# First full kernel for a one-layer ViT tower: patch embedding, causal attention and spiking feed-forward, software-pipelined over image pairs with hand-placed semaphores

A Trainium2 kernel in raw Bass, reviewed for correctness before it was run.

## The reference

~~~python
import numpy as np
import jax
import jax.numpy as jnp
def _softmax(x, axis=-1):
    return jax.nn.softmax(x, axis=axis)
def _gelu(x):
    return jax.nn.gelu(x, approximate=True)
def _silu(x):
    return jax.nn.silu(x)
def _sigmoid(x):
    return jax.nn.sigmoid(x)
def _layernorm(x, axis=-1, eps=1e-05):
    m = jnp.mean(x, axis=axis, keepdims=True)
    v = jnp.var(x, axis=axis, keepdims=True)
    return (x - m) / jnp.sqrt(v + eps)
def _scatter_add(tgt, idx, src, axis=0):
    return tgt.at[idx].add(src)
def _segment_sum(src, seg, n):
    return jax.ops.segment_sum(src, seg, n)
kernel_name = 'mk_vit_tower_cls_d1_tok_img1024_r4_a12e31'
def setup_inputs(seed: int=0):
    np.random.seed(seed)
    _w = jnp.asarray
    def _rec_inputs():
        import jax
        import jax.numpy as jnp
        _rk = jax.random.key(seed)
        x = -0.000356955 + 1 * jax.random.normal(jax.random.fold_in(_rk, 1), (64, 3, 224, 224), jnp.float32)
        cls_tok = 0.02 * jax.random.normal(jax.random.fold_in(_rk, 5), (1, 1, 256), jnp.float32)
        return (x, cls_tok)
    x, cls_tok = _rec_inputs()
    def _L0_tok_setup():
        import jax, jax.numpy as jnp
        import numpy as np
        PATCH = 16
        EMBED = 256
        key = jax.random.key(seed)
        kx, kw = jax.random.split(key, 2)
        x = jax.random.normal(kx, (128, 3, 224, 224), dtype=jnp.float32)
        in_feat = PATCH * PATCH * 3
        W = jax.random.normal(kw, (EMBED, in_feat), dtype=jnp.float32) * 0.02
        b = jnp.zeros((EMBED,), dtype=jnp.float32)
        return {'x': x, 'W': W, 'b': b}
    _L0_tok_all = _L0_tok_setup()
    _L0_tok_in = {k: v for k, v in _L0_tok_all.items() if k in ('W', 'b')}
    del _L0_tok_all
    def _L0_attn_setup():
        import jax, jax.numpy as jnp
        import numpy as np
        N_HEADS = 16
        EPS = 1e-06
        key = jax.random.key(seed)
        ks = jax.random.split(key, 5)
        B, N, D, H = (4, 512, 256, N_HEADS)
        x = jax.random.normal(ks[0], (B, N, D), dtype=jnp.float32)
        Wq = jax.random.normal(ks[1], (D, D), dtype=jnp.float32) * D ** (-0.5)
        Wk = jax.random.normal(ks[2], (D, D), dtype=jnp.float32) * D ** (-0.5)
        Wv = jax.random.normal(ks[3], (D, D), dtype=jnp.float32) * D ** (-0.5)
        Wo = jax.random.normal(ks[4], (D, D), dtype=jnp.float32) * D ** (-0.5)
        q_scale = jnp.ones((H,), dtype=jnp.float32)
        k_scale = jnp.ones((H,), dtype=jnp.float32)
        return {'x': x, 'Wq': Wq, 'Wk': Wk, 'Wv': Wv, 'Wo': Wo, 'q_scale': q_scale, 'k_scale': k_scale}
    _L0_attn_all = _L0_attn_setup()
    _L0_attn_in = {k: v for k, v in _L0_attn_all.items() if k in ('Wq', 'Wk', 'Wv', 'Wo', 'q_scale', 'k_scale')}
    del _L0_attn_all
    def _L0_ffn_setup():
        import jax, jax.numpy as jnp
        import numpy as np
        import math
        BETA = 0.9
        THRESHOLD = 1.0
        NUM_STEPS = 5
        ALPHA = 2.0
        @jax.custom_vjp
        def spike_fn(u):
            return (u > 0).astype(u.dtype)
        def _spike_fwd(u):
            return (spike_fn(u), u)
        def _spike_bwd(u, g):
            s = jnp.pi / 2.0 * ALPHA * u
            return (g * (ALPHA / 2.0) / (1.0 + s * s),)
        spike_fn.defvjp(_spike_fwd, _spike_bwd)
        key = jax.random.key(seed)
        k1, k2, k3 = jax.random.split(key, 3)
        n_embd = 256
        x = jax.random.normal(k1, (4, 512, n_embd), dtype=jnp.float32)
        W_fc = jax.random.normal(k2, (4 * n_embd, n_embd), dtype=jnp.float32) / math.sqrt(n_embd)
        W_proj = jax.random.normal(k3, (n_embd, 4 * n_embd), dtype=jnp.float32) / math.sqrt(4 * n_embd)
        return {'x': x, 'W_fc': W_fc, 'W_proj': W_proj}
    _L0_ffn_all = _L0_ffn_setup()
    _L0_ffn_in = {k: v for k, v in _L0_ffn_all.items() if k in ('W_fc', 'W_proj')}
    del _L0_ffn_all
    return {'x': x, 'cls_tok': cls_tok, 'L0_tok_W': _L0_tok_in['W'], 'L0_tok_b': _L0_tok_in['b'], 'L0_attn_Wq': _L0_attn_in['Wq'], 'L0_attn_Wk': _L0_attn_in['Wk'], 'L0_attn_Wv': _L0_attn_in['Wv'], 'L0_attn_Wo': _L0_attn_in['Wo'], 'L0_attn_q_scale': _L0_attn_in['q_scale'], 'L0_attn_k_scale': _L0_attn_in['k_scale'], 'L0_ffn_W_fc': _L0_ffn_in['W_fc'], 'L0_ffn_W_proj': _L0_ffn_in['W_proj']}
def reference(x, cls_tok, L0_tok_W, L0_tok_b, L0_attn_Wq, L0_attn_Wk, L0_attn_Wv, L0_attn_Wo, L0_attn_q_scale, L0_attn_k_scale, L0_ffn_W_fc, L0_ffn_W_proj):
    import jax
    import jax.numpy as jnp
    def _L0_tok_ref(x, W, b):
        import jax, jax.numpy as jnp
        import numpy as np
        PATCH = 16
        EMBED = 256
        p = PATCH
        B, C, H, Wd = x.shape
        gh, gw = (H // p, Wd // p)
        patches = x.reshape(B, C, gh, p, gw, p).transpose(0, 1, 2, 4, 3, 5)
        patches = patches.reshape(B, gh * gw, p * p * C)
        return jnp.einsum('bnk,ek->bne', patches, W) + b
    def _L0_attn_ref(x, Wq, Wk, Wv, Wo, q_scale, k_scale):
        import jax, jax.numpy as jnp
        import numpy as np
        N_HEADS = 16
        EPS = 1e-06
        B, N, D = x.shape
        H = N_HEADS
        hd = D // H
        q = jax.nn.silu(x @ Wq.T)
        k = jax.nn.silu(x @ Wk.T)
        v = jax.nn.silu(x @ Wv.T)
        q = q.reshape(B, N, H, hd).transpose(0, 2, 1, 3)
        k = k.reshape(B, N, H, hd).transpose(0, 2, 1, 3)
        v = v.reshape(B, N, H, hd).transpose(0, 2, 1, 3)
        r_q = jnp.linalg.norm(q, axis=-1, keepdims=True)
        r_k = jnp.linalg.norm(k, axis=-1, keepdims=True)
        q_dir = q / (r_q + EPS)
        k_dir = k / (r_k + EPS)
        scores = jnp.einsum('bhnd,bhmd->bhnm', q_dir, k_dir)
        sq = q_scale[None, :, None, None]
        sk = k_scale[None, :, None, None]
        scores = scores * (r_q * sq) * (jnp.swapaxes(r_k, -2, -1) * sk)
        mask = jnp.tril(jnp.ones((N, N), dtype=bool))
        scores = jnp.where(mask, scores, -jnp.inf)
        probs = jax.nn.softmax(scores, axis=-1)
        out = jnp.einsum('bhnm,bhmd->bhnd', probs, v)
        out = out.transpose(0, 2, 1, 3).reshape(B, N, D)
        return out @ Wo.T
    def _L0_ffn_ref(x, W_fc, W_proj):
        import jax, jax.numpy as jnp
        import numpy as np
        import math
        BETA = 0.9
        THRESHOLD = 1.0
        NUM_STEPS = 5
        ALPHA = 2.0
        @jax.custom_vjp
        def spike_fn(u):
            return (u > 0).astype(u.dtype)
        def _spike_fwd(u):
            return (spike_fn(u), u)
        def _spike_bwd(u, g):
            s = jnp.pi / 2.0 * ALPHA * u
            return (g * (ALPHA / 2.0) / (1.0 + s * s),)
        spike_fn.defvjp(_spike_fwd, _spike_bwd)
        h = jnp.square(jax.nn.relu(jnp.einsum('bsd,fd->bsf', x, W_fc)))
        y = jnp.einsum('bsf,df->bsd', h, W_proj)
        def step(mem, _):
            reset = jax.lax.stop_gradient(spike_fn(mem - THRESHOLD))
            mem_new = BETA * mem + y - reset * THRESHOLD
            spk = spike_fn(mem_new - THRESHOLD)
            return (mem_new, spk)
        mem0 = jnp.zeros_like(y)
        _, spks = jax.lax.scan(step, mem0, None, length=NUM_STEPS)
        return jnp.sum(spks, axis=0) / NUM_STEPS
    h = _L0_tok_ref(x, L0_tok_W, L0_tok_b)
    h = jnp.concatenate([jnp.broadcast_to(cls_tok, (h.shape[0], 1, h.shape[2])), h], axis=1)
    h = h + _L0_attn_ref(_layernorm(h, axis=-1), L0_attn_Wq, L0_attn_Wk, L0_attn_Wv, L0_attn_Wo, L0_attn_q_scale, L0_attn_k_scale)
    h = h + _L0_ffn_ref(_layernorm(h, axis=-1), L0_ffn_W_fc, L0_ffn_W_proj)
    return h
_drawn_inputs = setup_inputs
def setup_inputs(seed=0):
    import zlib
    import numpy as np
    out = dict(_drawn_inputs(seed))
    spreads = {'L0_tok_b': (0.0, 0.1), 'L0_attn_q_scale': (1.0, 0.2), 'L0_attn_k_scale': (1.0, 0.2)}
    factors = {}
    for name, (base, spread) in spreads.items():
        noise = np.random.default_rng([zlib.crc32(name.encode()), seed]).standard_normal(out[name].shape)
        drawn = base * np.exp(spread * noise) if base else spread * noise
        out[name] = jnp.asarray(drawn.astype(out[name].dtype))
    for name, factor in factors.items():
        out[name] = (out[name] * factor).astype(out[name].dtype)
    return out
~~~

## The kernel

A first version; none has passed the check yet.

The kernel runs 64 images as 32 pairs through patch embedding, layer norm, 16-head norm-gated causal attention and a feed-forward block whose output is a spike count. One global list, `ORDER`, interleaves up to four pairs, and every engine walks its own share of that list with counted semaphores. Scores use three-way bf16 splits stacked into 96 contraction rows, with the row maximum carried in three more rows. Probabilities are split into two fp16 parts and values into three bf16 parts, and the spike scan is replaced by five exact thresholds, so the result stays close to fp32.

~~~python
from contextlib import ExitStack
import numpy as np
import concourse.bass as bass
from concourse import mybir
F32 = mybir.dt.float32
F32R = mybir.dt.float32r
BF16 = mybir.dt.bfloat16
F16 = mybir.dt.float16
I32 = mybir.dt.int32
ALU = mybir.AluOpType
ACT = mybir.ActivationFunctionType
AX = mybir.AxisListType
IMAGES = 64
PAIRS = IMAGES // 2
PATCHES = 196
TOK = PATCHES + 1
T2 = 2 * TOK
D = 256
KIN = 768
HEADS = 16
HD = D // HEADS
FF = 4 * D
P = 128
KC, DC, FC = KIN // P, D // P, FF // P
TAIL = TOK - P
ROWS = (P, TAIL)
VW = 50
NEG = -1e30
LN_EPS = 1e-5
NORM_EPS = 1e-6
RSQRT_SEED = float(0x5F3759DF)
Q_PARTS = (0, 0, 1, 1, 0, 2)
K_PARTS = (0, 1, 0, 1, 2, 0)
KROWS = HD * len(Q_PARTS)
STEPS, BETA, THRESHOLD = 5, 0.9, 1.0
USE_A = {("embed", 0): (0, 0), ("embed", 1): (1, 0), ("turn", 0): (0, 1), ("turn", 1): (1, 1),
         ("back", 0): (0, 2), ("back", 1): (1, 2), ("qk", 0): (0, 3), ("qk", 1): (1, 3),
         ("qk", 2): (0, 4), ("qk", 3): (1, 4), ("norm", 0): (0, 5), ("v", 0): (1, 5), ("v", 1): (0, 6),
         ("v", 2): (1, 6), ("v", 3): (0, 7), ("g", 0): (1, 7), ("g", 1): (0, 8), ("g", 2): (1, 8), ("g", 3): (0, 9)}
N_A = (10, 9)
USE_C = {("wo", 0): (0, 0), ("wo", 1): (1, 0), ("turn", 0): (0, 1), ("turn", 1): (1, 1),
         ("back", 0): (0, 2), ("back", 1): (1, 2), ("ffn2", 0): (0, 7), ("ffn2", 1): (1, 7)}
USE_C.update({("ffn1", f): (f % 2, 3 + f // 2) for f in range(FC)})
N_C = (8, 8)
N_S = 2 * (HEADS + 1)
N_ST = 2 * HEADS
def spike_thresholds():
    f = np.float32
    def count(y):
        mem, n = f(0), 0
        for _ in range(STEPS):
            mem = f(f(f(BETA) * mem) + y) - f(mem - f(THRESHOLD) > 0)
            n += int(mem - f(THRESHOLD) > 0)
        return n
    out = []
    for want in range(1, STEPS + 1):
        lo, hi = int(f(0.01).view(np.int32)), int(f(2.0).view(np.int32))
        while hi - lo > 1:
            mid = (lo + hi) // 2
            if count(np.int32(mid).view(np.float32)) >= want:
                hi = mid
            else:
                lo = mid
        out.append(float(np.int32(lo).view(np.float32)))
    return out
def attention_head(s, behind):
    n = s - 4 - behind
    lag = 0
    if n < 0:
        n, lag = n + 2 * HEADS, -1
    return (1, lag - 1, n) if n < HEADS else (0, lag, n - HEADS)
def order():
    fill = {s: [] for s in range(2 * HEADS)}
    def put(slot, step, k, lag):
        fill[slot].append((step, k, lag))
    put(0, "embed_mm", 0, 1)
    put(3, "embed_out", 0, 1)
    put(3, "embed_mm", 1, 1)
    put(6, "embed_out", 1, 1)
    put(7, "turn1_mm", 0, 1)
    put(7, "turn1_mm", 1, 1)
    put(8, "stats1", 0, 1)
    put(8, "rstd1", 0, 1)
    put(10, "apply1", 0, 1)
    put(10, "back1_mm", 0, 1)
    put(10, "back1_mm", 1, 1)
    put(11, "back1_out", 0, 1)
    put(11, "back1_out", 1, 1)
    for c in range(4):
        put(11 + c, "qk_mm", c, 1)
        put(12 + c, "silu_qk", c, 1)
        put(13 + c, "square", c, 1)
    put(16, "norm_mm", 0, 1)
    put(17, "norm_out", 0, 1)
    for t in range(4):
        put(17 + t // 2, "v_mm", t, 1)
        put(18 + t // 2, "silu_v", t, 1)
        put(22 + t // 2, "split_v", t, 1)
    put(23, "gate", 0, 1)
    for c in range(4):
        put(24 + c // 2, "g_mm", c, 1)
        put(25 + c // 2, "q_hat", c, 1)
        put(26 + c // 2, "split_q", c, 1)
    put(28, "restack", 0, 1)
    for f in range(FC):
        put(5 + f + (f > 3), "ffn1_mm", f, -2)
        put(6 + f + (f > 3), "ffn1_out", f, -2)
    put(16, "ffn2_mm", 0, -2)
    put(20, "ffn2_mm", 1, -2)
    put(22, "spikes", 0, -2)
    put(8, "ot_mm", 0, -1)
    put(9, "ot_out", 0, -1)
    put(25, "ot_mm", 1, -1)
    put(26, "ot_out", 1, -1)
    put(27, "wo_mm", 0, -1)
    put(27, "wo_mm", 1, -1)
    put(28, "wo_out", 0, -1)
    put(28, "wo_out", 1, -1)
    put(29, "turn2_mm", 0, -1)
    put(29, "turn2_mm", 1, -1)
    put(30, "stats2", 0, -1)
    put(30, "rstd2", 0, -1)
    put(31, "apply2", 0, -1)
    put(31, "back2_mm", 0, -1)
    put(31, "back2_mm", 1, -1)
    put(1, "back2_out", 0, -2)
    put(1, "back2_out", 1, -2)
    put(29, "keep_h", 0, 0)
    out = []
    for s in range(2 * HEADS):
        if s == 0:
            out += [("max_mm", 1, -1), ("max_out", 1, -1)]
        if s == HEADS:
            out += [("max_mm", 0, 0), ("max_out", 0, 0)]
        out.append(("score", s, 0))
        for step, behind in (("st", 0), ("p", 1), ("pv", 2), ("o", 3)):
            img, lag, h = attention_head(s, behind)
            out.append((step, img * HEADS + h, lag))
        out += fill[s]
    return out
ORDER = order()
LOOP_FROM = 3
def program(nc, x_t, w_tok, b_tok, cls, w_qk, w_v, w_o, w_fc, w_proj, q_scale, k_scale,
            eye, row_mask, key_mask, head_rows, head_cols, out_t):
    thresholds = spike_thresholds()
    with ExitStack() as ctx:
        def sb(name, shape, dt=F32):
            return ctx.enter_context(nc.sbuf_tensor(name, shape, dt))
        def psum(name):
            return ctx.enter_context(nc.psum_tensor(name, [P, 512], F32))
        def sem(name):
            return ctx.enter_context(nc.semaphore(name))
        wtok = sb("wtok", [P, KC, D])
        btok = sb("btok", [P, DC])
        clsT = sb("clsT", [P, DC])
        wqk = sb("wqk", [P, DC, 2 * D])
        wv = sb("wv", [P, DC, D])
        wo = sb("wo", [P, DC, D])
        wfc = sb("wfc", [P, DC, FF])
        wproj = sb("wproj", [P, FC, D])
        qsc = sb("qsc", [P, DC])
        ksc = sb("ksc", [P, DC])
        sc = sb("sc", [P, 4])
        eyef = sb("eyef", [P, P])
        eyeb = sb("eyeb", [P, P], BF16)
        rowmask = sb("rowmask", [P, P + TOK])
        keymask = sb("keymask", [P, P], BF16)
        hrows = sb("hrows", [P, 4, P], F32R)
        hcols = sb("hcols", [2 * HEADS, 4, P], F32R)
        x_sb = sb("x_sb", [P, KC, 2 * PATCHES])
        hA = [sb(f"hA{b}", [P, DC, 2, TOK]) for b in range(2)]
        hC = sb("hC", [P, DC, T2])
        st1 = sb("st1", [P, 4, 6])
        mv1 = sb("mv1", [P, 4, 2])
        nw1 = sb("nw1", [P, 3, 4])
        nt = sb("nt", [P, 4, D])
        lnT = sb("lnT", [P, DC, T2])
        th = sb("th", [P, 4, T2])
        s2 = sb("s2", [P, 4, T2])
        sq = sb("sq", [P, 4, T2], F32R)
        r2 = sb("r2", [2 * HEADS, T2])
        nwr = sb("nwr", [2 * HEADS, 2, T2])
        g_sb = sb("g_sb", [2 * HEADS, T2], F32R)
        parts = [sb(f"part{j}", [P, 4, T2], BF16) for j in range(3)]
        tv = sb("tv", [P, 4, D])
        v2 = sb("v2", [P, 4, D])
        qst = [sb(f"qst{b}", [KROWS + 3, HEADS, T2], BF16) for b in range(2)]
        kst = [sb(f"kst{b}", [KROWS + 3, HEADS * T2 + 64], BF16) for b in range(2)]
        vst = [sb(f"vst{b}", [P, 4, HEADS, VW], BF16) for b in range(2)]
        mx = sb("mx", [P, 2, 2, HEADS])
        mr = sb("mr", [HEADS, TOK])
        mp = sb("mp", [HEADS, 3, TOK], BF16)
        p32 = sb("p32", [P, 2, TOK + TAIL])
        p1 = sb("p1", [P, 2, TOK + TAIL], F16)
        p2 = sb("p2", [P, 2, TOK + TAIL], F16)
        rd = sb("rd", [P, 4, HEADS])
        ot = sb("ot", [P, 4, HEADS, HD])
        oT = sb("oT", [P, DC, 2, TOK])
        h1 = sb("h1", [P, DC, T2])
        st2 = sb("st2", [P, 4, 6])
        mv2 = sb("mv2", [P, 4, 2])
        nw2 = sb("nw2", [P, 3, 4])
        l2T = sb("l2T", [P, DC, T2])
        rr = sb("rr", [P, 2, T2])
        hs = sb("hs", [P, FC, T2])
        cn = sb("cn", [P, DC, T2])
        hrowsf = hs[:, 0:4, 0:P]
        hcolsf = hs[0:2 * HEADS, 4:8, 0:P]
        keymaskf = hs[:, 0, P:2 * P]
        bankA = [psum("bankA0"), psum("bankA1")]
        bankC = [psum("bankC0"), psum("bankC1")]
        bankS, bankST, bankO, bankX = psum("bankS"), psum("bankST"), psum("bankO"), psum("bankX")
        fullA, freeA = [sem("fullA0"), sem("fullA1")], [sem("freeA0"), sem("freeA1")]
        fullC, freeC = [sem("fullC0"), sem("fullC1")], [sem("freeC0"), sem("freeC1")]
        fullS, freeS = sem("fullS"), sem("freeS")
        fullST, freeST = sem("fullST"), sem("freeST")
        freeO = sem("freeO")
        fullX, freeX = sem("fullX"), sem("freeX")
        s_w = sem("weights_in")
        s_const = sem("constants_ready")
        s_x = sem("x_in")
        s_hc = sem("h_kept")
        s_bn1, s_ag1, s_ln1 = sem("bn_stats_1"), sem("bn_aggr_1"), sem("rstd_1_steps")
        s_bn2, s_ag2, s_ln2 = sem("bn_stats_2"), sem("bn_aggr_2"), sem("rstd_2_steps")
        s_th, s_sq = sem("tanh_qk"), sem("squares")
        s_rn, s_rec = sem("norm_steps"), sem("norm_reciprocal")
        s_q1, s_r1, s_q2, s_q3 = sem("qk_part1"), sem("qk_rest"), sem("qk_part2"), sem("qk_part3")
        s_tv, s_v1, s_rv, s_v2, s_v3 = sem("tanh_v"), sem("v_part1"), sem("v_rest"), sem("v_part2"), sem("v_part3")
        s_stack = sem("stack_in")
        s_m1, s_m2, s_m3, s_mrow = sem("max_part1"), sem("max_part2"), sem("max_part3"), sem("max_rows_in")
        s_p1, s_p2, s_pv = sem("p_part1"), sem("p_part2"), sem("pv_done")
        s_ot = sem("heads_divided")
        s_hs = sem("ffn_hidden")
        s_cn, s_ow, s_out = sem("count_steps"), sem("out_ready"), sem("out_stored")
        block = ctx.enter_context(nc.Block())
        def need(eng, s, value):
            if isinstance(value, int) and value <= 0:
                return
            eng.wait_ge(s, value)
        def need_alone(eng, s, value):
            need(eng, s, value)
            eng.nop(nofuse=True)
        def run(eng, mine):
            def peeled(i):
                for step, k, lag in ORDER:
                    if step in mine and 0 <= i + lag < PAIRS:
                        mine[step](i + lag, (i + lag) % 2, k)
            for i in range(-1, LOOP_FROM):
                peeled(i)
            with eng.Fori(LOOP_FROM, PAIRS - 2, 2) as i:
                for u in range(2):
                    for step, k, lag in ORDER:
                        if step in mine:
                            mine[step](i + (u + lag), (LOOP_FROM + u + lag) % 2, k)
            for i in range(PAIRS - 1, PAIRS + 2):
                peeled(i)
        @block.sync
        def _(sp):
            loads = [(wtok[:, :, :], w_tok), (btok[:, :], b_tok), (clsT[:, :], cls), (eyef[:, :], eye),
                     (wqk[:, :, :], w_qk), (wv[:, :, :], w_v), (hrowsf, head_rows), (hcolsf, head_cols),
                     (qsc[:, :], q_scale), (ksc[:, :], k_scale), (rowmask[:, :], row_mask),
                     (keymaskf, key_mask), (wo[:, :, :], w_o), (wfc[:, :, :], w_fc), (wproj[:, :, :], w_proj)]
            for dst, src in loads:
                sp.dma_start(dst, src).then_inc(s_w, 16)
            def load_x(p, b, k):
                need(sp, fullA[1], N_A[1] * (p - 1) + 1)
                sp.dma_start(x_sb[:, :, :], x_t[p].rearrange("p (k n) -> p k n", k=KC)).then_inc(s_x, 16)
            def keep_h(p, b, k):
                need(sp, freeA[0], N_A[0] * p + 1)
                need(sp, freeA[1], N_A[1] * p + 1)
                need(sp, freeC[0], N_C[0] * (p - 1) + 1)
                need(sp, freeC[1], N_C[1] * (p - 1) + 1)
                sp.dma_start(hC[:, :, :], hA[b][:, :, :, :].rearrange("p c i n -> p c (i n)")).then_inc(s_hc, 16)
            def restack(p, b, k):
                need(sp, fullST, N_ST * (p - 1))
                need(sp, s_q1, 4 * (p + 1))
                need(sp, s_q2, 4 * (p + 1))
                need(sp, s_q3, 4 * (p + 1))
                for c in range(DC):
                    for j in range(len(Q_PARTS)):
                        rows = slice(HD * j, HD * (j + 1))
                        heads = slice(8 * c, 8 * (c + 1))
                        sp.dma_start(qst[b][rows, heads, :], parts[Q_PARTS[j]][:, c, :]).then_inc(s_stack, 16)
                        kview = kst[b][rows, 8 * c * T2:8 * (c + 1) * T2].rearrange("d (h n) -> d h n", h=8)
                        sp.dma_start(kview, parts[K_PARTS[j]][:, 2 + c, :]).then_inc(s_stack, 16)
            def max_rows(p, b, img):
                need(sp, s_m3, 2 * p + img + 1)
                for j in range(3):
                    sp.dma_start(qst[b][KROWS + j:KROWS + j + 1, :, img * TOK:(img + 1) * TOK],
                                 mp[:, j, :]).then_inc(s_mrow, 16)
            def store(p, b, k):
                need(sp, s_ow, 2 * (p + 1))
                sp.dma_start(out_t[p].rearrange("p (c n) -> p c n", c=DC), cn[:, :, :]).then_inc(s_out, 16)
            run(sp, {"embed_mm": lambda p, b, k: load_x(p, b, k) if k == 0 else None,
                     "keep_h": keep_h, "restack": restack, "max_out": max_rows, "spikes": store})
            sp.wait_ge(s_out, 16 * PAIRS)
        @block.tensor
        def _(pe):
            pe.wait_ge(s_const, 1)
            pe.wait_ge(s_w, 16 * 15)
            def take(bank, free, per, p, use):
                need(pe, free[bank], per[bank] * p + use)
            def embed(p, b, m):
                bank, use = USE_A["embed", m]
                need(pe, s_x, 16 * (p + 1))
                take(bank, freeA, N_A, p, use)
                for k in range(KC):
                    mm = pe.matmul(bankA[bank][:, 0:2 * PATCHES], wtok[:, k, m * P:(m + 1) * P], x_sb[:, k, :],
                                   start=(k == 0), stop=(k == KC - 1))
                mm.then_inc(fullA[bank], 1)
            def turn(p, img, src, banks, full, free, per, uses):
                bank, use = uses["turn", img]
                take(0, free, per, p, 1)
                take(1, free, per, p, 1)
                for c in range(2):
                    for m in range(DC):
                        n0 = c * P
                        mm = pe.transpose(banks[bank][0:ROWS[c], c * D + m * P:c * D + (m + 1) * P],
                                          src(m, img, n0, n0 + ROWS[c]), eyef[:, :])
                mm.then_inc(full[bank], 1)
            def back(p, m, src, banks, full, free, per, uses):
                bank, use = uses["back", m]
                take(0, free, per, p, 2)
                take(1, free, per, p, 2)
                for t in range(4):
                    n0 = (t // 2) * TOK + (t % 2) * P
                    r = ROWS[t % 2]
                    mm = pe.transpose(banks[bank][:, n0:n0 + r], src[0:r, t, m * P:(m + 1) * P], eyef[0:r, 0:r])
                mm.then_inc(full[bank], 1)
            def qk(p, b, c):
                bank, use = USE_A["qk", c]
                take(1 - bank, freeA, N_A, p, 3)
                take(bank, freeA, N_A, p, use)
                for k in range(DC):
                    mm = pe.matmul(bankA[bank][:, 0:T2], wqk[:, k, c * P:(c + 1) * P], lnT[:, k, :],
                                   start=(k == 0), stop=(k == DC - 1))
                mm.then_inc(fullA[bank], 1)
            def v(p, b, t):
                bank, use = USE_A["v", t]
                n0, r = (t // 2) * TOK + (t % 2) * P, ROWS[t % 2]
                take(bank, freeA, N_A, p, use)
                for k in range(DC):
                    mm = pe.matmul(bankA[bank][0:r, 0:D], lnT[:, k, n0:n0 + r], wv[:, k, :],
                                   start=(k == 0), stop=(k == DC - 1))
                mm.then_inc(fullA[bank], 1)
            def norm(p, b, _k):
                bank, use = USE_A["norm", 0]
                need(pe, s_sq, 4 * (p + 1))
                take(bank, freeA, N_A, p, use)
                for c in range(4):
                    mm = pe.matmul(bankA[bank][:, 0:T2], hrows[:, c, :], sq[:, c, :], start=(c == 0), stop=(c == 3))
                mm.then_inc(fullA[bank], 1)
            def g(p, b, c):
                bank, use = USE_A["g", c]
                need(pe, s_rn, 16 * (p + 1))
                take(bank, freeA, N_A, p, use)
                pe.matmul(bankA[bank][:, 0:T2], hcols[:, c, :], g_sb[:, :], start=True,
                          stop=True).then_inc(fullA[bank], 1)
            def score(p, b, s):
                img, h = s // HEADS, s % HEADS
                if s == 0:
                    need(pe, s_stack, 16 * 24 * (p + 1))
                need(pe, freeS, N_S * p + img * (HEADS + 1) + h)
                q0, k0 = img * TOK, h * T2 + img * TOK
                pe.matmul(bankS[:, 0:P], qst[b][0:KROWS, h, q0:q0 + P], kst[b][0:KROWS, k0:k0 + P],
                          start=True, stop=True)
                pe.matmul(bankS[0:TAIL, P:P + TOK], qst[b][0:KROWS, h, q0 + P:q0 + TOK],
                          kst[b][0:KROWS, k0:k0 + TOK], start=True, stop=True).then_inc(fullS, 1)
            def max_turn(p, b, img):
                use = N_S * p + img * (HEADS + 1) + HEADS
                need(pe, freeS, use)
                pe.transpose(bankS[0:HEADS, 0:P], mx[:, img, 0, :], eyef[:, :])
                pe.transpose(bankS[0:HEADS, P:TOK], mx[0:TAIL, img, 1, :], eyef[0:TAIL, 0:TAIL]).then_inc(fullS, 1)
            def st(p, b, n):
                img, h = n // HEADS, n % HEADS
                if h == 0:
                    need(pe, s_mrow, 16 * 3 * (2 * p + img + 1))
                need(pe, freeST, N_ST * p + n)
                q0, k0 = img * TOK, h * T2 + img * TOK
                pe.matmul(bankST[:, 0:TOK], kst[b][:, k0:k0 + P], qst[b][:, h, q0:q0 + TOK], start=True, stop=False,
                          skip_group_check=True)
                pe.matmul(bankST[:, 0:P], eyeb[:, :], keymask[:, :], start=False, stop=True, skip_group_check=True)
                pe.matmul(bankST[:, TOK:TOK + TAIL], kst[b][:, k0 + P:k0 + 2 * P], qst[b][:, h, q0 + P:q0 + TOK],
                          start=True, stop=False, skip_group_check=True)
                pe.matmul(bankST[:, TOK:TOK + TAIL], eyeb[:, :], keymask[:, 0:TAIL], start=False, stop=True,
                          skip_group_check=True).then_inc(fullST, 1)
            def pv(p, b, n):
                img, h = n // HEADS, n % HEADS
                if n == 0:
                    need(pe, s_v2, 4 * (p + 1))
                    need(pe, s_v3, 4 * (p + 1))
                need(pe, s_p2, N_ST * p + n + 1)
                if n % 4 == 0:
                    need(pe, freeO, 8 * p + n // 4)
                w, hh, t = n % 2, h % 4, 2 * img
                o0 = bankO[:, hh * VW:(hh + 1) * VW]
                o1 = bankO[0:TAIL, (4 + hh) * VW:(5 + hh) * VW]
                pe.matmul(o0, p1[:, w, 0:P], vst[b][:, t, h, :], start=True, stop=False, skip_group_check=True)
                pe.matmul(o0, p2[:, w, 0:P], vst[b][:, t, h, :], start=False, stop=True, skip_group_check=True)
                pe.matmul(o1, p1[:, w, P:TOK], vst[b][:, t, h, :], start=True, stop=False, skip_group_check=True)
                pe.matmul(o1, p2[:, w, P:TOK], vst[b][:, t, h, :], start=False, stop=False, skip_group_check=True)
                pe.matmul(o1, p1[0:TAIL, w, TOK:], vst[b][0:TAIL, t + 1, h, :], start=False, stop=False,
                          skip_group_check=True)
                pe.matmul(o1, p2[0:TAIL, w, TOK:], vst[b][0:TAIL, t + 1, h, :], start=False, stop=True,
                          skip_group_check=True).then_inc(s_pv, 1)
            def ot_turn(p, b, img):
                need(pe, s_ot, 8 * p + 4 * (img + 1))
                need(pe, freeX, 2 * p + img)
                for m in range(DC):
                    for c in range(2):
                        r = ROWS[c]
                        mm = pe.transpose(bankX[:, m * TOK + c * P:m * TOK + c * P + r],
                                          ot[0:r, 2 * img + c, 8 * m:8 * (m + 1), :].rearrange("p h d -> p (h d)"),
                                          eyef[0:r, 0:r])
                mm.then_inc(fullX, 1)
            def project(p, b, m):
                bank, use = USE_C["wo", m]
                need(pe, freeX, 2 * (p + 1))
                take(bank, freeC, N_C, p, use)
                for k in range(DC):
                    mm = pe.matmul(bankC[bank][:, 0:T2], wo[:, k, m * P:(m + 1) * P],
                                   oT[:, k, :, :].rearrange("p i n -> p (i n)"), start=(k == 0), stop=(k == DC - 1))
                mm.then_inc(fullC[bank], 1)
            def ffn1(p, b, f):
                bank, use = USE_C["ffn1", f]
                take(1 - bank, freeC, N_C, p, 3)
                take(bank, freeC, N_C, p, use)
                for k in range(DC):
                    mm = pe.matmul(bankC[bank][:, 0:T2], wfc[:, k, f * P:(f + 1) * P], l2T[:, k, :],
                                   start=(k == 0), stop=(k == DC - 1))
                mm.then_inc(fullC[bank], 1)
            def ffn2(p, b, m):
                bank, use = USE_C["ffn2", m]
                need(pe, s_hs, FC * (p + 1))
                take(bank, freeC, N_C, p, use)
                for f in range(FC):
                    mm = pe.matmul(bankC[bank][:, 0:T2], wproj[:, f, m * P:(m + 1) * P], hs[:, f, :],
                                   start=(f == 0), stop=(f == FC - 1))
                mm.then_inc(fullC[bank], 1)
            run(pe, {
                "embed_mm": embed,
                "turn1_mm": lambda p, b, k: turn(p, k, lambda m, i, a, e: hA[b][:, m, i, a:e],
                                                 bankA, fullA, freeA, N_A, USE_A),
                "back1_mm": lambda p, b, k: back(p, k, nt, bankA, fullA, freeA, N_A, USE_A),
                "qk_mm": qk, "v_mm": v, "norm_mm": norm, "g_mm": g,
                "score": score, "max_mm": max_turn, "st": st, "pv": pv, "ot_mm": ot_turn, "wo_mm": project,
                "turn2_mm": lambda p, b, k: turn(p, k, lambda m, i, a, e: h1[:, m, i * TOK + a:i * TOK + e],
                                                 bankC, fullC, freeC, N_C, USE_C),
                "back2_mm": lambda p, b, k: back(p, k, nt, bankC, fullC, freeC, N_C, USE_C),
                "ffn1_mm": ffn1, "ffn2_mm": ffn2})
        @block.scalar
        def _(act):
            act.wait_ge(s_w, 16 * 15)
            act.wait_ge(s_const, 1)
            def embed_out(p, b, m):
                bank, use = USE_A["embed", m]
                need(act, s_hc, 16 * (p - 1))
                need(act, fullA[bank], N_A[bank] * p + use + 1)
                act.activation(hA[b][:, m, :, 1:TOK], bankA[bank][:, 0:2 * PATCHES].rearrange("p (i n) -> p i n", i=2),
                               ACT.Identity, bias=btok[:, m:m + 1]).then_inc(freeA[bank], 1)
            def back_out(p, m, dst, banks, full, free, per, uses):
                bank, use = uses["back", m]
                need(act, full[bank], per[bank] * p + use + 1)
                act.activation(dst[:, m, :], banks[bank][:, 0:T2], ACT.Copy).then_inc(free[bank], 1)
            def tanh_qk(p, b, c):
                bank, use = USE_A["qk", c]
                need(act, s_q3, 4 * p)
                need(act, fullA[bank], N_A[bank] * p + use + 1)
                act.activation(th[:, c, :], bankA[bank][:, 0:T2], ACT.Tanh, scale=0.5).then_inc(s_th, 1)
            def square(p, b, c):
                bank, use = USE_A["qk", c]
                need(act, freeA[bank], N_A[bank] * p + use + 1)
                act.activation(sq[:, c, :], s2[:, c, :], ACT.Square, scale=0.5).then_inc(s_sq, 1)
            def norm_out(p, b, k):
                bank, use = USE_A["norm", 0]
                need(act, s_rn, 16 * p)
                need(act, fullA[bank], N_A[bank] * p + use + 1)
                act.activation(r2[:, :], bankA[bank][0:2 * HEADS, 0:T2], ACT.Copy).then_inc(freeA[bank], 1)
            def tanh_v(p, b, t):
                bank, use = USE_A["v", t]
                r = ROWS[t % 2]
                need(act, s_v3, 4 * p)
                need(act, fullA[bank], N_A[bank] * p + use + 1)
                act.activation(tv[0:r, t, :], bankA[bank][0:r, 0:D], ACT.Tanh, scale=0.5).then_inc(s_tv, 1)
            def split_v(p, b, t):
                bank, use = USE_A["v", t]
                r = ROWS[t % 2]
                heads = lambda a: a[0:r, t, :].rearrange("p (h d) -> p h d", h=HEADS)
                need(act, s_pv, N_ST * (p - 1))
                need(act, freeA[bank], N_A[bank] * p + use + 1)
                act.activation(vst[b][0:r, t, :, 0:HD], heads(v2), ACT.Copy).then_inc(s_v1, 1)
                need(act, s_rv, 4 * p + t + 1)
                act.activation(vst[b][0:r, t, :, HD:2 * HD], heads(tv), ACT.Copy).then_inc(s_v2, 1)
            def split_q(p, b, c):
                bank, use = USE_A["g", c]
                need(act, s_stack, 16 * 24 * p)
                need(act, freeA[bank], N_A[bank] * p + use + 1)
                act.activation(parts[0][:, c, :], th[:, c, :], ACT.Copy, scale=sc[:, c:c + 1]).then_inc(s_q1, 1)
                need(act, s_r1, 4 * p + c + 1)
                act.activation(parts[1][:, c, :], th[:, c, :], ACT.Copy).then_inc(s_q2, 1)
            def max_out(p, b, img):
                need(act, s_mrow, 16 * 3 * (2 * p + img))
                need(act, fullS, N_S * p + img * (HEADS + 1) + HEADS + 1)
                act.activation(mp[:, 0, :], bankS[0:HEADS, 0:TOK], ACT.Copy).then_inc(s_m1, 1)
                need(act, freeS, N_S * p + (img + 1) * (HEADS + 1))
                act.activation(mp[:, 1, :], mr[:, :], ACT.Copy).then_inc(s_m2, 1)
            def exp(p, b, n):
                need(act, s_p2, N_ST * p + n - 1)
                need(act, fullST, N_ST * p + n + 1)
                act.activation(p32[:, n % 2, :], bankST[:, 0:TOK + TAIL], ACT.Exp).then_inc(freeST, 1)
            def part1(p, b, n):
                need(act, s_pv, N_ST * p + n - 1)
                need(act, freeST, N_ST * p + n + 1)
                act.activation(p1[:, n % 2, :], p32[:, n % 2, :], ACT.Copy).then_inc(s_p1, 1)
            def ot_out(p, b, img):
                need(act, fullX, 2 * p + img + 1)
                act.activation(oT[:, :, img, :], bankX[:, 0:2 * TOK].rearrange("p (m n) -> p m n", m=DC),
                               ACT.Copy).then_inc(freeX, 1)
            def relu(p, b, f):
                bank, use = USE_C["ffn1", f]
                need(act, s_hs, FC * p + f - 1)
                need(act, fullC[bank], N_C[bank] * p + use + 1)
                act.activation(rr[:, f % 2, :], bankC[bank][:, 0:T2], ACT.Relu).then_inc(freeC[bank], 1)
            run(act, {
                "embed_out": embed_out,
                "back1_out": lambda p, b, k: back_out(p, k, lnT, bankA, fullA, freeA, N_A, USE_A),
                "silu_qk": tanh_qk, "square": square, "norm_out": norm_out, "silu_v": tanh_v, "split_v": split_v,
                "split_q": split_q, "max_out": max_out, "st": exp, "p": part1, "ot_out": ot_out,
                "back2_out": lambda p, b, k: back_out(p, k, l2T, bankC, fullC, freeC, N_C, USE_C),
                "ffn1_out": relu})
        @block.vector
        def _(dve):
            dve.wait_ge(s_w, 16 * 15)
            for b in range(2):
                dve.memset(kst[b][:, HEADS * T2:], 0.0)
                dve.memset(kst[b][KROWS:KROWS + 3, 0:HEADS * T2], -1.0)
                dve.memset(vst[b][:, :, :, 3 * HD:3 * HD + 1], 2.0)
                dve.memset(vst[b][:, :, :, 3 * HD + 1:], 0.0)
            dve.memset(mv1[:, :, :], 1.0)
            dve.memset(mv2[:, :, :], 1.0)
            dve.tensor_copy(eyeb[:, :], eyef[:, :])
            dve.tensor_copy(keymask[:, :], keymaskf)
            dve.tensor_copy(hrows[:, :, :], hrowsf)
            dve.tensor_copy(hcols[:, :, :], hcolsf)
            for b in range(2):
                for img in range(2):
                    dve.tensor_copy(hA[b][:, :, img, 0], clsT[:, :])
            dve.memset(sc[:, 2:4], 1.0)
            dve.scalar_tensor_tensor(out=sc[:, 0:2], in0=qsc[:, :], scalar=0.25, in1=ksc[:, :],
                                     op0=ALU.mult, op1=ALU.mult).then_inc(s_const, 1)
            def stats(p, banks, full, per, st, mv, s_bn, s_ag):
                for t in range(4):
                    img, r = t // 2, ROWS[t % 2]
                    need(dve, full[img], per[img] * p + 2)
                    dve.bn_stats(st[0:r, t, :], banks[img][0:r, (t % 2) * D:(t % 2 + 1) * D]).then_inc(s_bn, 1)
                for t in range(4):
                    r = ROWS[t % 2]
                    need_alone(dve, s_bn, 4 * p + t + 1)
                    dve.bn_aggr(mv[0:r, t, :], st[0:r, t, :]).then_inc(s_ag, 1)
            def apply(p, banks, free, mv, nw, dst, s_ln):
                need(dve, s_ln, 14 * (p + 1))
                for t in range(4):
                    img, r = t // 2, ROWS[t % 2]
                    ins = dve.tensor_scalar(dst[0:r, t, :], banks[img][0:r, (t % 2) * D:(t % 2 + 1) * D],
                                            mv[0:r, t, 0:1], nw[0:r, 1, t:t + 1], ALU.subtract, ALU.mult)
                    if t % 2:
                        ins.then_inc(free[img], 1)
            def silu_qk(p, b, c):
                bank, use = USE_A["qk", c]
                need(dve, s_th, 4 * p + c + 1)
                dve.scalar_tensor_tensor(out=s2[:, c, :], in0=th[:, c, :], scalar=1.0, in1=bankA[bank][:, 0:T2],
                                         op0=ALU.add, op1=ALU.mult).then_inc(freeA[bank], 1)
            def silu_v(p, b, t):
                bank, use = USE_A["v", t]
                r = ROWS[t % 2]
                need(dve, s_tv, 4 * p + t + 1)
                dve.scalar_tensor_tensor(out=v2[0:r, t, :], in0=tv[0:r, t, :], scalar=1.0, in1=bankA[bank][0:r, 0:D],
                                         op0=ALU.add, op1=ALU.mult).then_inc(freeA[bank], 1)
            def split_v(p, b, t):
                r = ROWS[t % 2]
                need(dve, s_v1, 4 * p + t + 1)
                dve.tensor_tensor(tv[0:r, t, :].rearrange("p (h d) -> p h d", h=HEADS),
                                  v2[0:r, t, :].rearrange("p (h d) -> p h d", h=HEADS),
                                  vst[b][0:r, t, :, 0:HD], ALU.subtract).then_inc(s_rv, 1)
            def gate(p, b, k):
                need(dve, s_rn, 16 * p + 15)
                dve.reciprocal(r2[:, :], nwr[:, 1, :]).then_inc(s_rec, 1)
            def q_hat(p, b, c):
                bank, use = USE_A["g", c]
                need(dve, fullA[bank], N_A[bank] * p + use + 1)
                dve.scalar_tensor_tensor(out=th[:, c, :], in0=bankA[bank][:, 0:T2], scalar=1.0, in1=s2[:, c, :],
                                         op0=ALU.subtract, op1=ALU.mult).then_inc(freeA[bank], 1)
            def split_q(p, b, c):
                need(dve, s_q1, 4 * p + c + 1)
                dve.scalar_tensor_tensor(out=th[:, c, :], in0=th[:, c, :], scalar=sc[:, c:c + 1],
                                         in1=parts[0][:, c, :], op0=ALU.mult, op1=ALU.subtract).then_inc(s_r1, 1)
            def score_max(p, b, s):
                img, h = s // HEADS, s % HEADS
                need_alone(dve, fullS, N_S * p + img * (HEADS + 1) + h + 1)
                dve.tensor_tensor_reduce(out=bankS[:, 0:P], in0=bankS[:, 0:P], in1=rowmask[:, 0:P], scale=1.0,
                                         scalar=2 * NEG, op0=ALU.add, op1=ALU.max, accum_out=mx[:, img, 0, h:h + 1])
                tail = bankS[0:TAIL, P:P + TOK]
                dve.tensor_tensor_reduce(out=tail, in0=tail, in1=rowmask[0:TAIL, P:P + TOK], scale=1.0,
                                         scalar=2 * NEG, op0=ALU.add, op1=ALU.max,
                                         accum_out=mx[0:TAIL, img, 1, h:h + 1]).then_inc(freeS, 1)
            def max_out(p, b, img):
                need(dve, s_m1, 2 * p + img + 1)
                dve.tensor_tensor(mr[:, :], bankS[0:HEADS, 0:TOK], mp[:, 0, :], ALU.subtract).then_inc(freeS, 1)
            def part2(p, b, n):
                need(dve, s_p1, N_ST * p + n + 1)
                dve.tensor_tensor(p2[:, n % 2, :], p32[:, n % 2, :], p1[:, n % 2, :], ALU.subtract).then_inc(s_p2, 1)
            def heads_out(p, b, n):
                if n % 4 != 3:
                    return
                g, img = (n % HEADS) // 4, n // HEADS
                need(dve, s_pv, N_ST * p + n + 1)
                need(dve, s_ot, 8 * p)
                for c in range(2):
                    r, t = ROWS[c], 2 * img + c
                    o = bankO[0:r, 4 * VW * c:4 * VW * (c + 1)].rearrange("p (h w) -> p h w", h=4)
                    dve.tensor_reduce(ot[0:r, t, 4 * g:4 * g + 4, :],
                                      o[:, :, 0:3 * HD].rearrange("p h (j d) -> p h d j", j=3), AX.X, ALU.add)
                    ins = dve.reciprocal(rd[0:r, t, 4 * g:4 * g + 4], o[:, :, 3 * HD])
                ins.then_inc(freeO, 1)
            def residual(p, b, m):
                bank, use = USE_C["wo", m]
                need(dve, s_hc, 16 * (p + 1))
                need(dve, s_ow, 2 * p)
                need(dve, fullC[bank], N_C[bank] * p + use + 1)
                dve.tensor_tensor(h1[:, m, :], bankC[bank][:, 0:T2], hC[:, m, :], ALU.add).then_inc(freeC[bank], 1)
            def spikes(p, b, k):
                for j in range(STEPS):
                    for m in range(DC):
                        bank, use = USE_C["ffn2", m]
                        y = bankC[bank][:, 0:T2]
                        if j == 0:
                            need(dve, s_out, 16 * p)
                            need(dve, fullC[bank], N_C[bank] * p + use + 1)
                            ins = dve.tensor_scalar(cn[:, m, :], y, thresholds[0], None, ALU.is_gt)
                        else:
                            need(dve, s_cn, 8 * p + 2 * (j - 1) + m + 1)
                            ins = dve.scalar_tensor_tensor(out=cn[:, m, :], in0=y, scalar=thresholds[j],
                                                           in1=cn[:, m, :], op0=ALU.is_gt, op1=ALU.add)
                        ins.then_inc(s_cn if j < STEPS - 1 else freeC[bank], 1)
                for m in range(DC):
                    bank, use = USE_C["ffn2", m]
                    need(dve, freeC[bank], N_C[bank] * (p + 1))
                    dve.scalar_tensor_tensor(out=cn[:, m, :], in0=cn[:, m, :], scalar=1.0 / STEPS, in1=h1[:, m, :],
                                             op0=ALU.mult, op1=ALU.add).then_inc(s_ow, 1)
            run(dve, {
                "stats1": lambda p, b, k: stats(p, bankA, fullA, N_A, st1, mv1, s_bn1, s_ag1),
                "apply1": lambda p, b, k: apply(p, bankA, freeA, mv1, nw1, nt, s_ln1),
                "silu_qk": silu_qk, "silu_v": silu_v, "split_v": split_v, "gate": gate, "q_hat": q_hat,
                "split_q": split_q, "score": score_max, "max_out": max_out, "p": part2, "o": heads_out,
                "wo_out": residual,
                "stats2": lambda p, b, k: stats(p, bankC, fullC, N_C, st2, mv2, s_bn2, s_ag2),
                "apply2": lambda p, b, k: apply(p, bankC, freeC, mv2, nw2, nt, s_ln2),
                "spikes": spikes})
        @block.gpsimd
        def _(pool):
            pool.wait_ge(s_const, 1)
            def newton(v, t, y, s, done):
                need_alone(pool, s, done)
                pool.tensor_scalar(y.bitcast(I32), v.bitcast(I32), -0.5, RSQRT_SEED, ALU.mult, ALU.add).then_inc(s, 1)
                for k in range(3):
                    pool.wait_ge(s, done + (4 * k + 1))
                    pool.tensor_tensor(t, y, y, ALU.mult).then_inc(s, 1)
                    pool.wait_ge(s, done + (4 * k + 2))
                    pool.tensor_tensor(t, t, v, ALU.mult).then_inc(s, 1)
                    need_alone(pool, s, done + (4 * k + 3))
                    pool.tensor_scalar(t, t, -0.5, 1.5, ALU.mult, ALU.add).then_inc(s, 1)
                    pool.wait_ge(s, done + (4 * k + 4))
                    pool.tensor_tensor(y, y, t, ALU.mult).then_inc(s, 1)
            def rstd(p, mv, nw, s_ag, s_ln):
                need_alone(pool, s_ag, 4 * (p + 1))
                pool.tensor_scalar(nw[:, 0, :], mv[:, :, 1], LN_EPS, None, ALU.add).then_inc(s_ln, 1)
                newton(nw[:, 0, :], nw[:, 2, :], nw[:, 1, :], s_ln, 14 * p + 1)
            def norm_out(p, b, k):
                bank, use = USE_A["norm", 0]
                need(pool, freeA[bank], N_A[bank] * p + use + 1)
                newton(r2[:, :], nwr[:, 0, :], nwr[:, 1, :], s_rn, 16 * p)
                need_alone(pool, s_rn, 16 * p + 13)
                pool.tensor_scalar(nwr[:, 0, :], nwr[:, 1, :], NORM_EPS, 0.0, ALU.mult, ALU.add).then_inc(s_rn, 1)
                need_alone(pool, s_rn, 16 * p + 14)
                pool.tensor_scalar(nwr[:, 1, :], nwr[:, 1, :], NORM_EPS, 1.0, ALU.mult, ALU.add).then_inc(s_rn, 1)
            def gate(p, b, k):
                need(pool, s_rec, p + 1)
                pool.tensor_tensor(g_sb[:, :], nwr[:, 0, :], r2[:, :], ALU.mult).then_inc(s_rn, 1)
            def split_v(p, b, t):
                r = ROWS[t % 2]
                need(pool, s_v2, 4 * p + t + 1)
                pool.tensor_tensor(vst[b][0:r, t, :, 2 * HD:3 * HD],
                                   tv[0:r, t, :].rearrange("p (h d) -> p h d", h=HEADS),
                                   vst[b][0:r, t, :, HD:2 * HD], ALU.subtract).then_inc(s_v3, 1)
            def split_q(p, b, c):
                need(pool, s_q2, 4 * p + c + 1)
                pool.tensor_tensor(parts[2][:, c, :], th[:, c, :], parts[1][:, c, :], ALU.subtract).then_inc(s_q3, 1)
            def max_out(p, b, img):
                need(pool, s_m2, 2 * p + img + 1)
                pool.tensor_tensor(mp[:, 2, :], mr[:, :], mp[:, 1, :], ALU.subtract).then_inc(s_m3, 1)
            def heads_out(p, b, n):
                if n % 4 != 3:
                    return
                g, img = (n % HEADS) // 4, n // HEADS
                need(pool, freeO, 8 * p + n // 4 + 1)
                for c in range(2):
                    r, t = ROWS[c], 2 * img + c
                    ins = pool.tensor_tensor(ot[0:r, t, 4 * g:4 * g + 4, :], ot[0:r, t, 4 * g:4 * g + 4, :],
                                             rd[0:r, t, 4 * g:4 * g + 4].unsqueeze(2).broadcast_to([r, 4, HD]),
                                             ALU.mult)
                ins.then_inc(s_ot, 1)
            def square_relu(p, b, f):
                bank, use = USE_C["ffn1", f]
                need(pool, freeC[bank], N_C[bank] * p + use + 1)
                pool.tensor_tensor(hs[:, f, :], rr[:, f % 2, :], rr[:, f % 2, :], ALU.mult).then_inc(s_hs, 1)
            run(pool, {
                "rstd1": lambda p, b, k: rstd(p, mv1, nw1, s_ag1, s_ln1),
                "norm_out": norm_out, "gate": gate, "split_v": split_v, "split_q": split_q, "max_out": max_out,
                "o": heads_out, "rstd2": lambda p, b, k: rstd(p, mv2, nw2, s_ag2, s_ln2),
                "ffn1_out": square_relu})
def kernel(x, cls_tok, L0_tok_W, L0_tok_b, L0_attn_Wq, L0_attn_Wk, L0_attn_Wv, L0_attn_Wo, L0_attn_q_scale,
           L0_attn_k_scale, L0_ffn_W_fc, L0_ffn_W_proj):
    import concourse.bacc as bacc
    from concourse.bass_utils import run_bass_kernel_spmd
    f = np.float32
    def features(w):
        w = np.asarray(w)
        return np.ascontiguousarray(w.T.reshape(w.shape[1] // P, P, w.shape[0]).transpose(1, 0, 2))
    n = np.asarray(x)
    patches = n.reshape(IMAGES, 3, 14, 16, 14, 16).transpose(0, 1, 2, 4, 3, 5).reshape(PAIRS, 2 * PATCHES, KC, P)
    x_t = np.ascontiguousarray(patches.transpose(0, 3, 2, 1)).reshape(PAIRS, P, KC * 2 * PATCHES)
    i, j = np.arange(P)[:, None], np.arange(P)[None, :]
    row_mask = np.zeros((P, P + TOK), f)
    row_mask[:, :P][j > i] = NEG
    row_mask[:, P:][np.arange(TOK)[None, :] > i + P] = NEG
    key_mask = np.zeros((P, P), f)
    key_mask[i > j] = NEG
    feature = np.arange(P)
    head_rows = np.zeros((P, 4, P), f)
    head_cols = np.zeros((2 * HEADS, 4, P), f)
    for c in range(4):
        head_rows[feature, c, 8 * c + feature % 8] = 1
        head_cols[8 * c + feature % 8, c, feature] = 1
    def per_feature(s):
        return np.ascontiguousarray(np.tile(np.asarray(s).reshape(DC, 8), (1, HD)).T)
    def feature_first(w):
        return np.asarray(w).reshape(DC, 8, HD, D).transpose(0, 2, 1, 3).reshape(D, D)
    arrays = {
        "x_t": x_t,
        "w_tok": features(L0_tok_W),
        "b_tok": np.ascontiguousarray(np.asarray(L0_tok_b).reshape(DC, P).T),
        "cls": np.ascontiguousarray(np.asarray(cls_tok).reshape(DC, P).T),
        "w_qk": features(np.concatenate([feature_first(L0_attn_Wq), feature_first(L0_attn_Wk)], 0)),
        "w_v": features(L0_attn_Wv),
        "w_o": features(L0_attn_Wo),
        "w_fc": features(L0_ffn_W_fc),
        "w_proj": features(L0_ffn_W_proj),
        "q_scale": per_feature(L0_attn_q_scale),
        "k_scale": per_feature(L0_attn_k_scale),
        "eye": np.eye(P, dtype=f),
        "row_mask": row_mask,
        "key_mask": key_mask,
        "head_rows": head_rows,
        "head_cols": head_cols,
    }
    nc = bacc.Bacc("TRN2", target_bir_lowering=False, num_devices=1)
    args = [nc.dram_tensor(name, a.shape, mybir.dt.from_np(a.dtype), kind="ExternalInput").ap()
            for name, a in arrays.items()]
    out_t = nc.dram_tensor("out_t", (PAIRS, P, DC * T2), F32, kind="ExternalOutput").ap()
    program(nc, *args, out_t)
    r = run_bass_kernel_spmd(nc, [arrays], core_ids=[0])
    got = r.results[0]["out_t"].reshape(PAIRS, P, DC, 2, TOK)
    return np.ascontiguousarray(got.transpose(0, 3, 4, 2, 1)).reshape(IMAGES, TOK, D)
~~~

## The check

The check is the build for the chip, then a run in the instruction-level simulator with its race detector on. The run must end, and the outputs must be finite and agree with the reference within bounds. The ways it can end:

A. it passes
B. a data race: two accesses to the same memory (SBUF, PSUM or DRAM) that nothing orders, a PSUM bank conflict among them
C. a semaphore race: a wait that different increments can meet, or an increment or clear that is not ordered with a wait and can change what the wait sees
D. deadlock or hang: instructions wait on each other for ever, whether the build finds the cycle, the simulator stops, or the run times out
E. NaN or inf turns up in an output or on the way
F. wrong values: finite, but they differ from the reference by more than the check allows
G. a read of memory that was never written or still holds another tile's data, or an access out of bounds
H. the build refuses the kernel: no space, an operand or instruction that the hardware rules do not allow, or a check of the builder such as low-precision accumulation
I. the chip stops the program with an error

## The review, before the run

**Schedule and deadlock.** The peeled range runs -1..2, `Fori(3, 30, 2)` covers 3..30 and the tail covers 31..33. With lags from -2 to 1, every pair 0..31 gets every step once. Inside the loop p stays in 1..31, and buffer parity is right because i is odd.

Nearly every wait looks back in `ORDER`. The exception is `pv` with n % 4 == 0, which waits for `o` of n-1, listed later in the same slot. DVE reaches that `o` using only the same slot's score and the previous slot's pv, so PE stalls without a cycle.

**Counts.**
- Bank A0 has 10 frees per pair (embed, apply, back, qk×2, norm, v×2, g×2) and A1 has 9. Both C banks have 8. These match `N_A` and `N_C`.
- `freeS` gets 17 per image, so `N_S` is 34.
- `s_rn` gets 13+1+1+1 = 16, `s_ln` gets 14, and `s_cn` gets 8.
- `s_stack` gets 2·6·2 = 24 DMAs. `s_mrow` gets 3 per image.
- The Trainium skill's DMA page says only the full increment proves that data landed. Every DMA wait here asks for a whole batch, and the next batch on that semaphore cannot issue before the previous one is consumed.
- `freeA` and `freeC` are incremented by both ACT and DVE, but a PE fill separates consecutive increments.

**Buffers used again.**
- `nt` serves both layer norms. `apply2` follows `turn2` on PE, which follows `back1`. The reverse direction holds through `turn1`.
- `qst`/`kst` restack waits `need(sp, fullST, N_ST * (p - 1))`, so pair p-2 is finished.
- `vst` waits `s_pv` for p-2.
- `p32` waits `s_p2` at n-1, and `p1`/`p2` wait `s_pv` at n-1. Both cover use n-2.
- `hA` is guarded by `s_hc`, `hC` by `freeC`, `cn` by `s_out`, `parts` by `s_stack`, and `mp` by `s_mrow`.
- `ot` for image 0 is rewritten only after `pv(p, 3)`, which PE issues after `ot_turn(p-1, 0)`.
- Same-engine read-after-write pairs are also semaphored: `need(act, freeST, ...)` in `part1`, `s_bn`, and the Newton steps.

**PSUM.** Eight tensors fill eight banks. The widest uses are 512, 400, 394 and 325 columns. Groups in `bankST` and `bankO` run one after another. A later `start=True` clears bits but not finished data, as the skill's PSUM page describes. ACT and DVE reads of `bankS` are ordered by `s_m1`.

**Reads of unwritten bytes.** The tail key block reads at most column 6107+256 = 6363 of 6368, and the 64-column pad is zeroed. Partitions 69..127 of that block always satisfy i > j, so the mask sends them to exp = 0. `mv1` and `mv2` are preset to 1.0 for the short rows.

**Space.** The SBUF tensors total about 209,200 bytes per partition before padding. The skill's SBUF page leaves about 208 KiB (212,992), so this fits with roughly 3 KiB spare.

**Layout and numerics.**
- Feature order is (chunk, d, head), and `hrows`, `hcols`, `per_feature` and the restack view agree with it.
- `g - 1` negates both q and k, so the product keeps its sign. The factor 0.25 undoes the doubled silu, and the 2.0 column does the same for v.
- Hand-tried y values give a nondecreasing spike count, as the bisection needs. An error near 1e-6 can still flip a few outputs by 0.2.

**Least trusted.** Builder acceptance comes first: fp16 `p1` against bf16 `vst` in one matmul, in-place `tensor_tensor_reduce` on PSUM, and restack DMAs whose sides have shapes [16, 8, 394] and [128, 394]. Element order matches in those DMAs, and no supplied rule forbids any of the three. The spike comparison comes second.

No unordered access or miscount was found.

A 0.52, B 0.08, C 0.04, D 0.03, E 0.02, F 0.12, G 0.02, H 0.16, I 0.01

Forecast: A

## The result

The version passed the check.

## Why

The run decides the outcome. The reasons below come from reading the code, and every slip named is not run.

**Attention pipeline.** `pv(n)` with n % 4 == 0 waits for `need(pe, freeO, 8 * p + n // 4)`. That increment comes from `o(n-1)`, which stands later in the same slot of `ORDER`. Before reaching it, DVE passes `score_max` and `part2(n+1)`. `part2(n+1)` waits on `s_p1` from ACT's `part1(n+1)`.

With m = n+1, the line `need(act, s_pv, N_ST * p + n - 1)` asks for `N_ST * p + n`. That is reached once `pv(n-1)` is done, one slot earlier, so the chain ends. The two slots of `p1` and `p2` make this bound safe. Had the wait asked for one more, ACT would need `pv(n)`, PE would need `o(n-1)`, and DVE would need `part1(n+1)`: a cycle.

**Reuse of `vst`.** `split_v` for pair p starts in slot 22 of iteration p-1. It waits with `need(act, s_pv, N_ST * (p - 1))` for all of pair p-2. The last such `pv` is image 1, head 15. Its exp is in slot 19, its `part1` in slot 20 and its `pv` in slot 21. Placed in slot 19, `split_v` would hold ACT before a `part1` that its own wait needs.

**Shared scratch.** `nt` serves both layer norms and no wait names it. PE order protects it. `apply2` is reached through `rstd2`, `stats2` and `turn2`, and PE issues `turn2` in slot 29, after `back1` in slot 10. `apply1` is reached through `turn1` in slot 7, after `back2` in slot 31 of the previous iteration. Moving `turn1` ahead of that `back2` would remove this path. The order itself would still hold, because before `apply1` DVE also waits on `fullS` for scores that PE issues after that `back2`.

**PSUM groups.** In `bankST`, the group on columns 0..196 ends with the mask matmul before the `start=True` at column 197. The later clear therefore meets only finished data. Interleaving the groups could make a later accumulating matmul overwrite a partial sum. `bankO` follows the same order.

**Unwritten bytes.** The tail key block always takes 128 columns, `k0 + P:k0 + 2 * P`. Its last read ends at 15·394 + 197 + 256 = 6363. The tensor has 6368 columns, and `dve.memset(kst[b][:, HEADS * T2:], 0.0)` fills the pad. Rows of real neighbouring keys are masked, since i ≥ 69 > j. Without that memset, the matmul would read memory never written. The memsets of `mv1` and `mv2` do the same for rows 69..127 that `bn_aggr` skips and `rstd` reads.

**Numbers.** The six pairs in `Q_PARTS` and `K_PARTS` keep the main cross products of three-way splits. The gate is computed as g = εy/(1+εy), and `q_hat` applies g − 1. Any rounding in the float32r products therefore disturbs only g, which is about 1e-6 divided by the head's norm. Passing g's complement near 1 through the same matmul would put any such rounding on the whole score. `thresholds` come from a float32 replay of the scan, compared with `is_gt`.

**Not settled.** The result gives no error size, so the margin against spike flips of 0.2 is unknown. No run leaves a wait, a memset or a `need_alone` out, so which are necessary is not shown. That the build takes fp16 `p1` against bf16 `vst` is shown by the pass alone.

## On a chip

A skill page on ScalarE gives measured `exp` errors up to 165 ULP and a budget of 4 for `tanh`. The code then feeds the result through strict `is_gt` thresholds, so whether the chip's own rounding flips more spike counts than the bounds allow is open. Speed is also not shown.

## The review in hindsight

The forecast was right. It rested on pairing the reuses of buffers with a counted wait or, for `nt` and `ot`, with PE's order, together with the bank and increment totals: 10 and 9 frees, 8 and 8, 34, 16, 14.

One step was thinner than it looked. The review says "DVE reaches that `o` using only the same slot's score and the previous slot's pv". In `ORDER`, the `p` step stands between them, so DVE also passes `part2(n+1)` and thereby depends on ACT's `part1(n+1)` in the same slot. The conclusion survives because `need(act, s_pv, N_ST * p + n - 1)` asks only for `pv(n-1)`. The review cited that line for buffer reuse but did not check it as a link in the deadlock argument.

The 0.16 on H was fair caution. The mixed fp16 and bf16 matmul, the in-place reduce on PSUM and the reshaping DMAs were each listed as least trusted, though no supplied rule forbade them, and the build took all three.

## What to carry to other kernels

In a kernel where every engine walks one shared order, look for waits on a step listed later in the same slot. Then follow every engine through each step it must pass first, including the ones that merely sit in between. Check that each "n minus one" wait matches the number of buffer slots, because the same number guards the data and keeps the wait chain open. When a read is padded to a full block, find both the write that fills the pad and the mask that removes it.
